# A change to a kernel

A Trainium2 kernel in raw Bass. Each change is traced through the code before it is run; then its result is given, and at the end why.

## The inputs

From the reference program:

~~~python
kernel_name = 'mk_perceiver_d1_seqx_r4_7905e2'
~~~

The reference program's inputs, by name, type and shape:

~~~text
x: float32 [2, 256, 256]
ctx_1024: float32 [2, 4096, 256]
L0_xattn_Wq: float32 [256, 256]
L0_xattn_bq: float32 [256]
L0_xattn_Wk: float32 [256, 256]
L0_xattn_bk: float32 [256]
L0_xattn_Wv: float32 [256, 256]
L0_xattn_bv: float32 [256]
L0_xattn_Wo: float32 [256, 256]
L0_xattn_bo: float32 [256]
L0_attn_W_kv: float32 [256, 64]
L0_attn_g_kv: float32 [64]
L0_attn_W_kdec: float32 [64, 256]
L0_attn_W_vdec: float32 [64, 256]
L0_attn_W_q: float32 [256, 128]
L0_attn_W_qdec: float32 [128, 256]
L0_attn_W_krope: float32 [256, 512]
L0_attn_W_qrope: float32 [128, 512]
L0_attn_W_o: float32 [256, 256]
L0_ffn_router_W: float32 [256, 8]
L0_ffn_router_b: float32 [8]
L0_ffn_W1: float32 [8, 256, 1024]
L0_ffn_b1: float32 [8, 1024]
L0_ffn_W2: float32 [8, 1024, 256]
L0_ffn_b2: float32 [8, 256]
~~~

## The kernel

This version passes the check below. Parts that the changes do not touch are left out, as marked.

~~~python
from contextlib import ExitStack
import numpy as np
import concourse.bass as bass
from concourse import mybir
F32 = mybir.dt.float32
BF16 = mybir.dt.bfloat16
ALU = mybir.AluOpType
ACT = mybir.ActivationFunctionType
AXX = mybir.AxisListType.X
P = 128
B, NQ, C = 2, 256, 256
NKV = 4096
H, D = 16, 16
TOK = B * NQ
TT = TOK // P
KT = C // P
CHUNK = 512
NCHUNK = B * NKV // CHUNK
CT = CHUNK // P
HG = 4
GROUPS = H // HG
NG = B * GROUPS
UNITS = NKV // P
QUARTERS = 4
MAXC = NKV // CHUNK
STACK = 6 * D
LN_EPS = 1e-5
E = 8
F = 1024
FT = F // P
TILES = TOK // P + E - 1
def wait_past(eng, sem, value):
    if not (isinstance(value, int) and value <= 0):
        eng.wait_ge(sem, value)
class Steps:
    def __init__(self, eng, sem):
        self.eng, self.sem, self.n, self.shift = eng, sem, 0, 0
    def mark(self, ins):
        self.n += 1
        ins.then_inc(self.sem, 1)
        return self.n + self.shift
    def link(self, ins):
        self.eng.wait_ge(self.sem, self.mark(ins))
def cross_attention(nc, top, t):
    with ExitStack() as ctx:
        def sb(name, shape, dt=F32):
            return ctx.enter_context(nc.sbuf_tensor(name, shape, dt))
        def ps(name, shape):
            return ctx.enter_context(nc.psum_tensor(name, shape, F32))
        def sem(name):
            return ctx.enter_context(nc.semaphore(name))
        x1, ident, identb = t["x1"], t["ident"], t["identb"]
        k_parts = nc.dram_tensor("k_parts", [NG, 3 * D, HG, NKV], BF16).ap()
        q_stack = nc.dram_tensor("q_stack", [NG, STACK, HG, NQ], BF16).ap()
        Q_ROWS = (0, 0, 0, 1, 1, 2)
        v_rows = nc.dram_tensor("v_rows", [NG, P, UNITS, HG, D + 1], F32).ap()
# ... lines 57 to 109 left out
        s_tc = sem("ctx_transposed_copied")
# ... lines 111 to 131 left out
        LOADS = 9
        HEAD_PAIR = 5
        head_banks = [score_b[:, 0:2, :].rearrange("p a n -> p (a n)"), score_b[:, 2:4, :].rearrange("p a n -> p (a n)")]
        def head_range(n):
            chunks, jobs = NCHUNK - 2 * HEAD_PAIR, HG * 2 * MAXC
            a = n - 2 * HEAD_PAIR
            return jobs * a // chunks, jobs * (a + 1) // chunks
        def free_job(p, base):
            return base + (p - 2 if p >= 3 else {0: -1, 1: 0, 2: -2}[p])
        HEAD_JOBS = HG * 2 * MAXC + 2
        BODY_JOBS = HEAD_JOBS + 1
        FIRST_T, LAST_T = 2, 27
        def max_jobs_at(tile):
            n, span = HG * 2 * MAXC, LAST_T - FIRST_T + 1
            a = n * max(0, min(span, tile - FIRST_T)) // span
            b = n * max(0, min(span, tile - FIRST_T + 1)) // span
            return range(a, b)
        block = ctx.enter_context(nc.Block())
        @block.gpsimd
        def _(eng):
            eng.memset(ident[:, :], 0.0).then_inc(s_pf, len(probs))
            eng.memset(identb[:, :], 0.0).then_inc(s_id, 1)
            eng.wait_ge(s_pf, len(probs))
            eng.wait_ge(s_id, 1)
            for m in (ident, identb):
                eng.affine_select(out=m[:, :], in_=m[:, :], compare_op=ALU.not_equal, fill=1.0,
                                  base=0, pattern=[[-1, P]], channel_multiplier=1).then_inc(s_id, 1)
            eng.wait_ge(s_id, 3)
            for n, v in enumerate(v_out):
                eng.memset(v[:], 1.0).then_inc(s_ones, 1)
                eng.wait_ge(s_ones, n + 1)
            for n, k in enumerate(kst):
                eng.memset(k[STACK:STACK + 2, :, :], 1.0).then_inc(s_ones, 1)
                eng.wait_ge(s_ones, n + 3)
        @block.sync
        def _(sp):
# ... lines 168 to 179 left out
            R = HG * D
# ... lines 181 to 187 left out
            HALF = NKV // CHUNK
# ... lines 189 to 199 left out
            def project(it, b, more):
                for s in range(2):
                    cn = it * 2 + s
                    n = cn + b * HALF
                    if more:
                        sp.wait_ge(s_tp, n + 1)
                        sp.dma_start(ctx_in[s][:], ctx_rows[:, bass.ds(n + 2, 1), :, :].rearrange("p o j c -> p (o j) c")).then_inc(s_ctx[s], 16)
                    store(s, n, b, cn)
            def load_queries(s, i):
                sp.dma_start(qst[s][0:STACK, :, :].rearrange("p j n -> p (j n)"),
                             q_stack[bass.ds(i, 1), :, :, :].rearrange("o p j n -> p (o j n)")).then_inc(s_q[s], 16)
            def load_keys(s, i, q):
                n = NKV // QUARTERS
                row = 0
                for part_rows in (3 * D, 2 * D, D):
                    src = k_parts[bass.ds(i, 1), 0:part_rows, :, q * n:(q + 1) * n].rearrange("o p j n -> p (o j) n")
                    sp.dma_start(kst[s][row:row + part_rows, :, q * n:(q + 1) * n], src).then_inc(s_kq[s][q], 16)
                    row += part_rows
            def load_values(s, i):
                src = v_rows[bass.ds(i, 1), :, :, :, :].rearrange("o p u h e -> p (o u h e)")
                sp.dma_start(vg[s][:].rearrange("p u h e -> p (u h e)"), src).then_inc(s_vg[s], 16)
            with sp.Fori(0, HALF // 2) as it:
                project(it, 0, True)
            sp.wait_ge(s_qst, 16 * 2 * B * len(Q_ROWS))
            for s in range(2):
                sp.wait_ge(s_ks[s], 2 * 16 * (NCHUNK // 4))
# ... lines 226 to 241 left out
            def next_group(s, i):
                for q in range(QUARTERS):
                    if q == QUARTERS - 1:
                        sp.wait_ge(s_sc, (i - 1) * UNITS)
                        load_queries(s, i)
                    sp.wait_ge(s_pf, (i - 2) * UNITS + (len(probs) + (UNITS // QUARTERS) * (q + 1)))
                    load_keys(s, i, q)
                load_values(s, i)
            with sp.Fori(1, NG // 2) as it:
                for s in range(2):
                    next_group(s, it * 2 + s)
            sp.wait_ge(t["s_aw"], 16 * len(t["attn_src"]))
        @block.scalar
        def _(act):
            act.wait_ge(s_var, 1)
            act.activation(sd[:, :, 1], sd[:, :, 0], ACT.Sqrt).then_inc(s_sd, 1)
            def copy_transposed(n, s):
                act.wait_ge(s_tp, n + 1)
                act.activation(ctxT[s][:, 0, :], banks[0][:, :], ACT.Copy).then_inc(s_tc, 1)
            def project(it, more):
                for s in range(2):
                    n = it * 2 + s
                    if more or s == 0:
                        copy_transposed(n + 1, 1 - s)
                    wait_past(act, s_kr, n)
                    for k in range(KT):
                        act.wait_ge(s_kp, n * KT + (k + 1))
                        act.activation(kf[:, k, :], banks[2 + k][:, :], ACT.Identity, bias=bk[:, k:k + 1]).then_inc(s_kf, 1)
                    act.wait_ge(s_kf, n * KT + KT)
                    wait_past(act, s_ks[s], it * 32)
                    act.activation(parts[s][:, :, 0, :], kf[:, :, :], ACT.Copy).then_inc(s_kh, 1)
                    act.wait_ge(s_vp, n + 1)
                    wait_past(act, s_vs[s], it * 16)
                    for g in range(GROUPS):
                        ins = act.activation(v_out[s][:, g, :, :, 0:D],
                                             score_a[:, :, g * HG * D:(g + 1) * HG * D].rearrange("p t (j d) -> p t j d", d=D),
                                             ACT.Copy)
                    ins.then_inc(s_vr, 1)
            act.wait_ge(s_w, LOADS * 16)
            act.wait_ge(s_ones, 4)
            copy_transposed(0, 0)
            project(0, True)
            with act.Fori(1, NCHUNK // 2 - 1) as it:
                project(it, True)
            project(NCHUNK // 2 - 1, False)
            def copy_output(i):
                act.wait_ge(s_pf, (i + 1) * UNITS + len(probs))
                act.activation(acc_s[:], acc, ACT.Copy).then_inc(s_af, 1)
            def probabilities(i, first):
                for u in range(UNITS):
                    n = i * UNITS + u
                    r = u % len(probs)
                    act.wait_ge(s_sc, n + 1)
                    act.wait_ge(s_pf, n + 1)
                    act.activation(probs[r][:].rearrange("p h n -> p (h n)"),
                                   scores[u % 2], ACT.Exp).then_inc(s_ex, 1)
                    if u == 0 and not first:
                        copy_output(i - 1)
            probabilities(0, True)
            with act.Fori(0, (NG - 2) // 2) as it:
                probabilities(it * 2 + 1, False)
                probabilities(it * 2 + 2, False)
            probabilities(NG - 1, False)
            copy_output(NG - 1)
        @block.vector
        def _(dve):
# ... lines 308 to 316 left out
            dve.wait_ge(s_v, last)
            v.tensor_scalar(sd[:, :, 0], mv[:, :, 1], LN_EPS, None, ALU.add).then_inc(s_var, 1)
            for i in range(TT):
                v.tensor_tensor(x1[:, i, :], x[:, i, :], bo[:, :], ALU.add)
            dve.wait_ge(s_sd, 1)
            st.link(v.reciprocal(sd[:, :, 0], sd[:, :, 1]))
            for i in range(TT):
                v.tensor_scalar(xn[:, i, :], x[:, i, :], mv[:, i, 0:1], sd[:, i, 0:1],
                                ALU.subtract, ALU.mult).then_inc(s_xn, 1)
            dve.wait_ge(s_xt, 1)
            for k in range(KT):
                v.tensor_copy(xT[:, k, :], banks[k][:, :]).then_inc(s_xts, 1)
            def split(src, dst, mid_sem, high):
                if high:
                    st.link(v.tensor_copy(dst[:, :, 0, :], src))
                st.link(v.tensor_tensor(rest[:], src, dst[:, :, 0, :], ALU.subtract))
                st.link(v.tensor_copy(dst[:, :, 1, :], rest[:]))
                v.tensor_tensor(dst[:, :, 2, :], rest[:], dst[:, :, 1, :], ALU.subtract).then_inc(mid_sem, 1)
            qf = xn[:].rearrange("p a c -> p (a c)").rearrange("p (k n) -> p k n", k=KT)
            dve.wait_ge(s_qp, 1)
            for k in range(KT):
                v.tensor_scalar(qf[:, k, :], banks[2 + k][:, :], bq[:, k:k + 1], D ** -0.5,
                                ALU.add, ALU.mult).then_inc(s_qf, 1)
            dve.wait_ge(s_qf, KT)
            split(qf, q3, s_qs, True)
            def copy_transposed(n, s):
                dve.wait_ge(s_tp, n + 1)
                v.tensor_copy(ctxT[s][:, 1, :], banks[1][:, :]).then_inc(s_tc, 1)
            def max_job(job, slot, k, c):
                dve.wait_ge(s_job, job + 1)
                v.reduce_max(maxes[:, k, c:c + 1], slot[:, :], AXX).then_inc(s_jd, 1)
            def make_shift(job):
                dve.wait_ge(s_jd, job)
                st.link(v.reduce_max(mrow[:], maxes[:], AXX))
                st.link(v.tensor_scalar(shift[:, :, 0], mrow[:], -1.0, None, ALU.mult))
                v.scalar_tensor_tensor(out=shift[:, :, 1], in0=mrow[:], scalar=-1.0, in1=shift[:, :, 0],
                                       op0=ALU.mult, op1=ALU.subtract).then_inc(s_sh, 1)
            def shift_job(job, slot, s, a):
                dve.wait_ge(s_job, job + 1)
                v.tensor_copy(qst[s][STACK:STACK + 2, 2 * a:2 * a + 2, :].rearrange("p h n -> p (h n)"),
                              slot[STACK:STACK + 2, :]).then_inc(s_jd, 1)
            def out_job(job, slot, i):
                dve.wait_ge(s_job, job + 1)
                dve.wait_ge(s_jd, job)
                rows = slot[:, 0:2 * P].rearrange("p (q j r) -> p q j r", q=2, j=HG)
                st.link(v.reciprocal(recip[:], rows[:, :, :, D]))
                v.tensor_tensor(o[:, :, bass.ds(i, 1), :, :].rearrange("p q o j d -> p q (o j) d"),
                                rows[:, :, :, 0:D], recip[:].unsqueeze(3).to_broadcast([P, 2, HG, D]),
                                ALU.mult).then_inc(s_jd, 1)
            PER_PAIR = 4
            def project(it, more, head=None):
# ... lines 368 to 384 left out
            def head_jobs(n, step):
                a, b = head_range(n)
                lots = [a, min(a + 5, b), min(a + 7, b), min(a + 9, b), b]
                for m in range(lots[step], lots[step + 1]):
                    max_job(m, head_banks[m % 2], m % 8, m // 8)
# ... lines 390 to 402 left out
            PER_LOOP = 6
            def group(slot_of, base, i, s, first, last):
                p = 0
                if not first:
# ... lines 407 to 432 left out
            for k in range(KT):
                v.tensor_scalar(oT[:, k, :], banks[k][:, :], bv[:, k:k + 1], None, ALU.add).then_inc(s_otc, 1)
            dve.wait_ge(s_y, 1)
            for i in range(TT):
                v.tensor_tensor(x1[:, i, :], score_a[:, i, :], x1[:, i, :], ALU.add).then_inc(t["s_x1"], 1)
        @block.tensor
        def _(pe):
# ... lines 440 to 452 left out
            def transposes(n, s, uses):
                pe.wait_ge(s_ctx[s], 16 * (uses + 1))
                wait_past(pe, s_tc, n * KT)
                for k in range(KT):
                    for j in range(CT):
                        mm = pe.transpose(banks[k][:, j * P:(j + 1) * P], ctx_in[s][:, j, k * P:(k + 1) * P], ident[:, :])
                mm.then_inc(s_tp, 1)
            def max_job(free, bank, s, m):
                k, c = m % 8, m // 8
                if free is not None:
                    pe.wait_ge(s_jd, free)
                pe.matmul(bank, qst[s][0:STACK, k // 2, (k % 2) * P:(k % 2 + 1) * P],
                          kst[s][0:STACK, k // 2, c * CHUNK:(c + 1) * CHUNK], start=True, stop=True).then_inc(s_job, 1)
            def project(it, more, head=False):
                for s in range(2):
                    n = it * 2 + s
                    todo = list(range(*head_range(n))) if head else []
                    def head_job():
                        if todo:
                            m = todo.pop(0)
                            if m == 0:
                                pe.wait_ge(s_q[0], 16)
                            if m % 16 == 0:
                                pe.wait_ge(s_kq[0][m // 16], 48)
                            max_job(m - 1 if m >= 2 else None, head_banks[m % 2], 0, m)
                    if more or s == 0:
                        transposes(n + 1, 1 - s, it + s)
                    pe.wait_ge(s_tc, n * KT + KT)
                    wait_past(pe, s_kf, n * KT)
                    for h in range(KT):
# ... lines 483 to 504 left out
            def shift_job(free, slot, a):
                pe.wait_ge(s_jd, free)
                for m in range(4):
                    mm = pe.matmul(slot[STACK:STACK + 2, m * P:(m + 1) * P], shift[:, 4 * a + m, :],
                                   identb[:, :], start=True, stop=True)
                mm.then_inc(s_job, 1)
            def out_job(free, slot, copied):
                pe.wait_ge(s_jd, free)
                pe.wait_ge(s_af, copied)
                for q in range(2):
                    mm = pe.transpose(slot[:, q * P:(q + 1) * P], acc_s[:, q * P:(q + 1) * P], ident[:, :])
                mm.then_inc(s_job, 1)
            def unit_scores(s, n, u):
                if n is not None:
                    pe.wait_ge(s_ex, n - 1)
                for j in range(HG):
                    mm = pe.matmul((score_a, score_b)[u % 2][:, j, :], kst[s][:, j, u * P:(u + 1) * P],
                                   qst[s][:, j, :], start=True, stop=True)
                mm.then_inc(s_sc, 1)
            def unit_values(s, n, u):
                pe.wait_ge(s_ex, n + 1)
                for j in range(HG):
                    mm = pe.matmul(acc[32 * j:32 * j + D + 1, :], vg[s][:, u, j, :], probs[u % len(probs)][:, j, :],
                                   start=(u == 0), stop=(u == UNITS - 1))
                mm.then_inc(s_pf, 1)
            def group(slot_of, base, free, i, s, uses, first, last):
                p = 0
                for u in range(UNITS):
# ... lines 533 to 535 left out
                    elif not last:
                        if u + 2 == UNITS:
                            pe.wait_ge(s_jd, base + p)
                        unit_scores(1 - s, n + 2, u + 2 - UNITS)
                    if u == 0:
# ... lines 541 to 568 left out
            for u in range(2):
                unit_scores(0, None, u)
            group(lambda p: side[(p + 2) % 3], HEAD_JOBS, lambda p: HEAD_JOBS + p - 2, 0, 0, 0, True, False)
            with pe.Fori(0, (NG - 2) // 2) as it:
                base = it * (2 * BODY_JOBS) + 2 * HEAD_JOBS
                group(lambda p: side[p % 3], base, lambda p: free_job(p, base), it * 2 + 1, 1, it, False, False)
                group(lambda p: side[(BODY_JOBS + p) % 3], base + BODY_JOBS, lambda p: base + (BODY_JOBS + p - 2),
                      it * 2 + 2, 0, it + 1, False, False)
            base = 2 * HEAD_JOBS + (NG - 2) * BODY_JOBS
            group(lambda p: side[p % 3], base, lambda p: free_job(p, base), NG - 1, 1, (NG - 2) // 2, False, True)
            out_job(base, side[1], NG)
            pe.wait_ge(s_jd, base + 2)
            for k in range(KT):
                for i in range(TT):
                    b, q = i // 2, i % 2
                    rows = o[:, q, b * GROUPS + 2 * k:b * GROUPS + 2 * k + 2, :, :].rearrange("p g j d -> p (g j d)")
                    mm = pe.transpose(banks[k][:, i * P:(i + 1) * P], rows, ident[:, :])
            mm.then_inc(s_ot, 1)
            pe.wait_ge(s_otc, KT)
            for i in range(TT):
                for k in range(KT):
                    mm = pe.matmul(score_a[:, i, :], oT[:, k, i * P:(i + 1) * P], wo[:, k, :],
                                   start=(k == 0), stop=(k == KT - 1))
            mm.then_inc(s_y, 1)
def latent_attention(nc, t):
    T = NQ
    RQ, RK, RD = 128, 64, 32
    HS = 64
    HD = RD + D
    PAIRS = H // 2
    SCALE = float(1.0 / np.sqrt(np.float32(HD)))
    with ExitStack() as ctx:
        def sb(name, shape, dt=F32):
            return ctx.enter_context(nc.sbuf_tensor(name, shape, dt))
        def sem(name):
            return ctx.enter_context(nc.semaphore(name))
        units = [(b, q, g) for b in range(B) for g in range(H // HG) for q in range(2)]
        x1, ident = t["x1"], t["ident"]
        w = t["attn_w"]
        stats = sb("a_stats", [P, TT, 6])
        mv = sb("a_mv", [P, TT, 2])
        sd = sb("a_sd", [P, TT, 2])
        xn = sb("a_xn", [P, TT, C])
        xT = sb("a_xT", [P, KT, TOK])
        qcT = sb("qcT", [RQ, TOK])
        kv = sb("kv", [P, TT, RK])
        kv2 = sb("kv2", [P, TT, RK])
        ms = sb("ms", [P, TT])
        rms = sb("rms", [P, TT])
        kvT = sb("kvT", [RK, TOK])
        rot = sb("rot", [P, 2, H, RD])
        q_rows = sb("q_rows", [P, TT, H, HS])
        k_rows = sb("k_rows", [P, TT, H, HS])
        v_rows = sb("va_rows", [P, TT, C])
        qT = sb("qT", [P, PAIRS, TOK])
        kT = sb("kT", [P, PAIRS, TOK])
        mask = sb("mask", [P, 2, T])
        zeros = sb("zeros", [P, C])
        sm = [sb(f"sm{i}", [P, HG, T]) for i in range(2)]
        pr = [sb(f"pr{i}", [P, HG, T]) for i in range(2)]
        prT = [sb(f"prT{i}", [P, HG, 2, P]) for i in range(2)]
        top = sb("a_top", [P, 2, HG])
        ntop = sb("a_ntop", [P, 2, HG])
        total = sb("a_total", [P, len(units), HG])
        rtot = sb("a_rtot", [P, len(units), HG])
        at = xn
        atT = xT
        pairs = [ctx.enter_context(nc.psum_tensor(f"a_bank{i}", [P, 2, 512], F32)) for i in range(4)]
        vbank = [pairs[i // 2][:, i % 2, :] for i in range(4)]
        abank = [pairs[2 + i // 2][:, i % 2, :] for i in range(4)]
        s_st = sem("a_steps")
        s_var = sem("a_variance_ready")
        s_sd = sem("a_deviation_ready")
        s_xn = sem("a_normed_ready")
        s_vw = sem("a_vector_bank_written")
        s_vr = sem("a_vector_bank_read")
        s_aw = sem("a_scalar_bank_written")
        s_ar = sem("a_scalar_bank_read")
        s_ms = sem("a_mean_square_ready")
        s_rms = sem("a_rms_ready")
        s_kvn = sem("a_latent_normed")
        s_pad = sem("a_padding_ready")
        s_qr = sem("a_query_rotated")
        s_qr2 = sem("a_query_content_copied")
        s_kr = sem("a_key_rotated")
        s_s = sem("a_scores_ready")
        s_sm = sem("a_scores_masked")
        s_nt = sem("a_maxima_ready")
        s_p = sem("a_probs_ready")
        s_t = sem("a_probs_transposed")
        s_tc = sem("a_probs_transposed_copied")
        s_o = sem("a_output_ready")
        s_on = sem("a_output_normed")
        s_ot = sem("a_out_transposed")
        s_otc = sem("a_out_transposed_copied")
        s_y = sem("a_out_product")
        NU = len(units)
        block = ctx.enter_context(nc.Block())
        @block.sync
        def _(sp):
            for dst, src in t["ffn_small"]:
                sp.dma_start(dst, src).then_inc(t["s_fw"], 16)
            for e in range(E):
                sp.dma_start(t["b2"][:, e, :], t["b2_in"][e, :].partition_broadcast(P)).then_inc(t["s_fw"], 16)
                sp.dma_start(t["w2"][:, e * FT:(e + 1) * FT, :], t["w2_in"][e, :, :].rearrange("(f p) c -> p f c", p=P)).then_inc(t["s_fw"], 16)
            sp.wait_ge(s_pad, 5)
            sp.dma_start(t["slots"].rearrange("(t p) c -> p t c", p=P),
                         zeros[:].unsqueeze(1).to_broadcast([P, TILES, C])).then_inc(t["s_zero"], 16)
            sp.wait_ge(t["s_fw"], 16 * t["n_fw"])
            sp.wait_ge(t["s_zero"], 16)
        @block.gpsimd
        def _(eng):
            eng.memset(q_rows[:], 0.0).then_inc(s_pad, 1)
            eng.memset(k_rows[:], 0.0).then_inc(s_pad, 1)
            eng.memset(mask[:], 0.0).then_inc(s_pad, 1)
            eng.wait_ge(s_pad, 3)
            eng.affine_select(out=mask[:], in_=mask[:], compare_op=ALU.is_ge, fill=-3.0e38,
                              base=0, pattern=[[P, 2], [-1, T]], channel_multiplier=1).then_inc(s_pad, 1)
            eng.memset(zeros[:], 0.0).then_inc(s_pad, 1)
        @block.vector
        def _(dve):
            st = Steps(dve, s_st)
            v = nc.vector
            job = [0]
            def vjob():
                job[0] += 1
                dve.wait_ge(s_vw, job[0])
                return vbank[(job[0] - 1) % 4]
            for i in range(TT):
                last = st.mark(v.bn_stats(stats[:, i, :], x1[:, i, :]))
            dve.wait_ge(s_st, last)
            for i in range(TT):
                last = st.mark(v.bn_aggr(mv[:, i, :], stats[:, i, :]))
            dve.wait_ge(s_st, last)
            v.tensor_scalar(sd[:, :, 0], mv[:, :, 1], LN_EPS, None, ALU.add).then_inc(s_var, 1)
            dve.wait_ge(s_sd, 1)
            st.link(v.reciprocal(sd[:, :, 0], sd[:, :, 1]))
            for i in range(TT):
                v.tensor_scalar(xn[:, i, :], x1[:, i, :], mv[:, i, 0:1], sd[:, i, 0:1],
                                ALU.subtract, ALU.mult).then_inc(s_xn, 1)
            for k in range(KT):
                v.tensor_copy(xT[:, k, :], vjob()).then_inc(s_vr, 1)
            bank = vjob()
            v.tensor_copy(kv[:].rearrange("p a c -> p (a c)"), bank[:, 0:TT * RK]).then_inc(s_vr, 1)
            dve.wait_ge(s_vr, job[0])
            st.link(v.tensor_tensor(kv2[:], kv[:], kv[:], ALU.mult))
            st.link(v.reduce_sum(ms[:], kv2[:], AXX))
            v.tensor_scalar(rms[:], ms[:], 1.0 / RK, 1e-6, ALU.mult, ALU.add).then_inc(s_ms, 1)
            dve.wait_ge(s_pad, 4)
            def rotate(rows, i, done):
                bank = vjob().rearrange("p (h d) -> p h d", d=RD)
                cos = w["cos"][:, i % 2, :].unsqueeze(1)
                sin = w["sin"][:, i % 2, :].unsqueeze(1)
                h2 = RD // 2
                if job[0] > 4:
                    dve.wait_ge(s_st, st.n)
                a = st.mark(v.tensor_tensor(rot[:, 0, :, :], bank, cos.to_broadcast([P, H, RD]), ALU.mult))
                v.tensor_tensor(rot[:, 1, :, 0:h2], bank[:, :, h2:RD], sin[:, :, 0:h2].to_broadcast([P, H, h2]), ALU.mult).then_inc(s_st, 1)
                st.n += 1
                v.tensor_tensor(rot[:, 1, :, h2:RD], bank[:, :, 0:h2], sin[:, :, h2:RD].to_broadcast([P, H, h2]), ALU.mult).then_inc(s_vr, 1)
                dve.wait_ge(s_vr, job[0])
                dve.wait_ge(s_st, st.n)
                v.tensor_tensor(rows[:, i, :, 0:RD], rot[:, 0, :, :], rot[:, 1, :, :], ALU.add).then_inc(done, 1)
                dve.wait_ge(done, i + 1)
            for i in range(TT):
                rotate(k_rows, i, s_kr)
            dve.wait_ge(s_rms, 1)
            st.link(v.reciprocal(ms[:], rms[:]))
            v.tensor_tensor(kv2[:], kv[:], ms[:].unsqueeze(2).to_broadcast([P, TT, RK]), ALU.mult).then_inc(s_kvn, 1)
            for i in range(TT):
                rotate(q_rows, i, s_qr)
            bank = vjob()
            v.tensor_scalar(kvT[:], bank[0:RK, :], w["g"][:, 0:1], None, ALU.mult).then_inc(s_vr, 1)
            for i in range(TT):
                for h in range(2):
                    v.tensor_copy(qT[:, 4 * h:4 * h + 4, i * P:(i + 1) * P],
                                  vjob().rearrange("p (a n) -> p a n", a=4)).then_inc(s_vr, 1)
            def maxima(u):
                b, q, g = units[u]
                n = P * (q + 1)
                dve.wait_ge(s_s, u + 1)
                if u >= 2:
                    dve.wait_ge(s_p, u - 1)
                rows = pairs[u % 2][:].rearrange("p a (c n) -> p c a n", c=2)
                masks = mask[:, q, 0:n].unsqueeze(1).unsqueeze(1).to_broadcast([P, 2, 2, n])
                v.tensor_tensor(sm[u % 2][:].rearrange("p (c a) n -> p c a n", c=2)[:, :, :, 0:n], rows[:, :, :, 0:n],
                                masks, ALU.add).then_inc(s_sm, 1)
                dve.wait_ge(s_sm, u + 1)
                st.link(v.reduce_max(top[:, u % 2, :], sm[u % 2][:, :, 0:n], AXX))
                v.tensor_scalar(ntop[:, u % 2, :], top[:, u % 2, :], -SCALE, None, ALU.mult).then_inc(s_nt, 1)
            def norm(u):
                b, q, g = units[u]
                dve.wait_ge(s_o, u + 1)
                st.link(v.reciprocal(rtot[:, u, :], total[:, u, :]))
                i = 2 * b + q
                v.tensor_tensor(at[:, i, g * HG * D:(g + 1) * HG * D].rearrange("p (j d) -> p j d", d=D),
                                abank[2 + u % 2][:, 0:HG * D].rearrange("p (j d) -> p j d", d=D),
                                rtot[:, u, :].unsqueeze(2).to_broadcast([P, HG, D]), ALU.mult).then_inc(s_on, 1)
            maxima(0)
            maxima(1)
            for u in range(NU):
                norm(u)
                if u + 2 < NU:
                    maxima(u + 2)
            dve.wait_ge(s_ot, 1)
            for k in range(KT):
                v.tensor_copy(atT[:, k, :], vbank[k]).then_inc(s_otc, 1)
            dve.wait_ge(s_y, 1)
            for i in range(TT):
                v.tensor_tensor(x1[:, i, :], pairs[1 + i // 2][:].rearrange("p a c -> p (a c)")[:, (i % 2) * C:(i % 2 + 1) * C],
                                x1[:, i, :], ALU.add).then_inc(t["s_x2"], 1)
        @block.scalar
        def _(act):
            job = [0]
            def ajob():
                job[0] += 1
                act.wait_ge(s_aw, job[0])
                return abank[(job[0] - 1) % 4]
            act.wait_ge(s_var, 1)
            act.activation(sd[:, :, 1], sd[:, :, 0], ACT.Sqrt).then_inc(s_sd, 1)
            act.activation(qcT[:], ajob(), ACT.Copy).then_inc(s_ar, 1)
            act.wait_ge(s_ms, 1)
            act.activation(rms[:], rms[:], ACT.Sqrt).then_inc(s_rms, 1)
            act.wait_ge(s_pad, 4)
            for i in range(TT):
                bank = ajob()
                act.activation(q_rows[:, i, :, RD:HD], bank[:, 0:C].rearrange("p (h d) -> p h d", d=D), ACT.Copy).then_inc(s_qr2, 1)
                act.activation(k_rows[:, i, :, RD:HD], bank[:, C:2 * C].rearrange("p (h d) -> p h d", d=D), ACT.Copy).then_inc(s_ar, 1)
                act.activation(v_rows[:, i, :], ajob()[:, 0:C], ACT.Copy).then_inc(s_ar, 1)
            for i in range(TT):
                for h in range(2):
                    act.activation(kT[:, 4 * h:4 * h + 4, i * P:(i + 1) * P],
                                   ajob().rearrange("p (a n) -> p a n", a=4), ACT.Copy).then_inc(s_ar, 1)
            def probabilities(u):
                b, q, g = units[u]
                n = P * (q + 1)
                act.wait_ge(s_nt, u + 1)
                if u >= 2:
                    act.wait_ge(s_t, u - 1)
                for j in range(HG):
                    ins = act.activation(pr[u % 2][:, j, 0:n], sm[u % 2][:, j, 0:n], ACT.Exp, bias=ntop[:, u % 2, j:j + 1],
                                         scale=SCALE, accum_out=total[:, u, j:j + 1])
                ins.then_inc(s_p, 1)
            def copy_probs(u):
                b, q, g = units[u]
                act.wait_ge(s_t, u + 1)
                if u >= 2:
                    act.wait_ge(s_o, u - 1)
                act.activation(prT[u % 2][:, :, 0:q + 1, :],
                               pairs[2][:].rearrange("p a c -> p (a c)").rearrange("p (j k n) -> p j k n", j=HG, k=2)[:, :, 0:q + 1, :],
                               ACT.Copy).then_inc(s_tc, 1)
            probabilities(0)
            for u in range(NU):
                if u + 1 < NU:
                    probabilities(u + 1)
                copy_probs(u)
        @block.tensor
        def _(pe):
            nv, na = [0], [0]
            def vring():
                nv[0] += 1
                if nv[0] > 4:
                    pe.wait_ge(s_vr, nv[0] - 4)
                return vbank[(nv[0] - 1) % 4]
            def aring():
                na[0] += 1
                if na[0] > 4:
                    pe.wait_ge(s_ar, na[0] - 4)
                return abank[(na[0] - 1) % 4]
            pe.wait_ge(s_xn, TT)
            for k in range(KT):
                bank = vring()
                for i in range(TT):
                    mm = pe.transpose(bank[:, i * P:(i + 1) * P], xn[:, i, k * P:(k + 1) * P], ident[:, :])
                mm.then_inc(s_vw, 1)
            pe.wait_ge(s_vr, KT)
# ... lines 845 to 860 left out
            for i in range(TT):
                pe.matmul(vring(), qcT[:, i * P:(i + 1) * P], w["wqr"][:, :], start=True, stop=True).then_inc(s_vw, 1)
            pe.wait_ge(s_kvn, 1)
            bank = vring()
            for i in range(TT):
                mm = pe.transpose(bank[0:RK, i * P:(i + 1) * P], kv2[:, i, :], ident[:, :])
            mm.then_inc(s_vw, 1)
            pe.wait_ge(s_vr, nv[0])
            for i in range(TT):
                bank = aring()
                pe.matmul(bank[:, 0:C], qcT[:, i * P:(i + 1) * P], w["wqd"][:, :], start=True, stop=True)
                pe.matmul(bank[:, C:2 * C], kvT[:, i * P:(i + 1) * P], w["wkd"][:, :], start=True, stop=True).then_inc(s_aw, 1)
                pe.matmul(aring()[:, 0:C], kvT[:, i * P:(i + 1) * P], w["wvd"][:, :], start=True, stop=True).then_inc(s_aw, 1)
            for i in range(TT):
                pe.wait_ge(s_qr, i + 1)
                pe.wait_ge(s_kr, i + 1)
                pe.wait_ge(s_qr2, i + 1)
                pe.wait_ge(s_ar, 3 + 2 * i)
                for h in range(2):
                    for rows, ring, s in ((q_rows, vring, s_vw), (k_rows, aring, s_aw)):
                        bank = ring()
                        for a in range(4):
                            c = 2 * (4 * h + a)
                            mm = pe.transpose(bank[:, a * P:(a + 1) * P],
                                              rows[:, i, c:c + 2, :].rearrange("p h d -> p (h d)"), ident[:, :])
                        mm.then_inc(s, 1)
            pe.wait_ge(s_vr, nv[0])
            pe.wait_ge(s_ar, na[0])
            def unit_scores(u):
                b, q, g = units[u]
                n = P * (q + 1)
                i = 2 * b + q
                if u >= 2:
                    pe.wait_ge(s_sm, u - 1)
                for j in range(HG):
                    h = g * HG + j
                    r = HS * (h % 2)
                    mm = pe.matmul(pairs[u % 2][:, j % 2, (j // 2) * T:(j // 2) * T + n],
                                   qT[r:r + HD, h // 2, i * P:(i + 1) * P], kT[r:r + HD, h // 2, b * T:b * T + n],
                                   start=True, stop=True)
                mm.then_inc(s_s, 1)
            def unit_transposes(u):
                b, q, g = units[u]
                pe.wait_ge(s_p, u + 1)
                if u >= 1:
                    pe.wait_ge(s_tc, u)
                for j in range(HG):
                    for k in range(q + 1):
                        c = (2 * j + k) * P
                        mm = pe.transpose(pairs[2][:].rearrange("p a c -> p (a c)")[:, c:c + P],
                                          pr[u % 2][:, j, k * P:(k + 1) * P], ident[:, :])
                mm.then_inc(s_t, 1)
            def unit_values(u):
                b, q, g = units[u]
                pe.wait_ge(s_tc, u + 1)
                if u >= 2:
                    pe.wait_ge(s_on, u - 1)
                for j in range(HG):
                    for k in range(q + 1):
                        h = g * HG + j
                        mm = pe.matmul(abank[2 + u % 2][:, j * D:(j + 1) * D], prT[u % 2][:, j, k, :],
                                       v_rows[:, 2 * b + k, h * D:(h + 1) * D], start=(k == 0), stop=(k == q))
                mm.then_inc(s_o, 1)
            unit_scores(0)
            unit_scores(1)
            unit_transposes(0)
            for u in range(NU):
                if u + 2 < NU:
                    unit_scores(u + 2)
                if u + 1 < NU:
                    unit_transposes(u + 1)
                unit_values(u)
            pe.wait_ge(s_on, NU)
            for k in range(KT):
                for i in range(TT):
                    mm = pe.transpose(vbank[k][:, i * P:(i + 1) * P], at[:, i, k * P:(k + 1) * P], ident[:, :])
            mm.then_inc(s_ot, 1)
            pe.wait_ge(s_otc, KT)
            for i in range(TT):
                for k in range(KT):
                    mm = pe.matmul(pairs[1 + i // 2][:].rearrange("p a c -> p (a c)")[:, (i % 2) * C:(i % 2 + 1) * C],
                                   atT[:, k, i * P:(i + 1) * P], w["wo"][:, k, :], start=(k == 0), stop=(k == KT - 1))
            mm.then_inc(s_y, 1)
def expert_layer(nc, t, out):
    with ExitStack() as ctx:
        def sb(name, shape, dt=F32):
            return ctx.enter_context(nc.sbuf_tensor(name, shape, dt))
        def ps(name, shape):
            return ctx.enter_context(nc.psum_tensor(name, shape, F32))
        def sem(name):
            return ctx.enter_context(nc.semaphore(name))
        x2, ident, w2, b1, b2, rw, rb, cst = (t[n] for n in ("x1", "ident", "w2", "b1", "b2", "rw", "rb", "cst"))
        slots, y_slots = t["slots"], nc.dram_tensor("y_slots", [TILES * P, C], F32).ap()
        stats = sb("f_stats", [P, TT, 6])
# ... lines 955 to 972 left out
        before = sb("before", [P, E, E])
# ... lines 974 to 987 left out
        bank = [ps(f"f_bank{i}", [P, 512]) for i in range(2)]
# ... lines 989 to 1018 left out
        def expert_of(eng, tile):
            return eng.value_load(expert_i[0:1, bass.ds(tile, 1)], min_val=0, max_val=E - 1)
        @block.gpsimd
        def _(eng):
            eng.memset(onesb[:], 1.0).then_inc(s_tri, 1)
            eng.wait_ge(s_tri, 1)
            eng.affine_select(out=upper[:], in_=onesb[:], compare_op=ALU.is_gt, fill=0.0,
                              base=0, pattern=[[1, P]], channel_multiplier=-1).then_inc(s_tri, 1)
            eng.wait_ge(s_slot, 1)
            eng.wait_ge(t["s_zero"], 16)
            for i in range(TT):
                eng.indirect_dma_start(slots, bass.IndirectOffsetOnAxis(ap=slot_u[:, i:i + 1], axis=0), xn[:, i, :], None).then_inc(s_sc, 16)
            for i in range(2):
                eng.wait_ge(s_yo[i], 16 * ((TILES + 1 - i) // 2))
            for i in range(TT):
                eng.indirect_dma_start(yg[:, i, :], None, y_slots, bass.IndirectOffsetOnAxis(ap=slot_u[:, i:i + 1], axis=0)).then_inc(s_yg, 16)
        @block.sync
        def _(sp):
            def load_w1(s, tile):
                e = expert_of(sp, tile)
                sp.dma_start(w1[s][:], t["w1_in"][bass.ds(e, 1), :, :].rearrange("o (k p) n -> p (o k) n", p=P)).then_inc(s_w1[s], 16)
            def store(s, tile):
                sp.wait_ge(s_ys, tile + 1)
                sp.dma_start(y_slots[bass.ds(tile * P, P), :], ys[s][:]).then_inc(s_yo[s], 16)
            sp.wait_ge(s_te, 1)
            for i in range(2):
                load_w1(i, i)
            sp.wait_ge(s_sc, 16 * TT)
            sp.dma_start(xs[:], slots.rearrange("(t p) c -> p t c", p=P)).then_inc(s_xs, 16)
            with sp.Fori(0, (TILES - 3) // 2) as it:
                for s in range(2):
                    tile = it * 2 + s
                    sp.wait_ge(s_h, tile + 1)
                    load_w1(s, tile + 2)
                    store(s, tile)
            sp.wait_ge(s_h, TILES - 2)
            load_w1(0, TILES - 1)
            for n in range(TILES - 3, TILES):
                store(n % 2, n)
            sp.wait_ge(s_f, TT)
            sp.dma_start(out.rearrange("b (q p) c -> p (b q) c", p=P), x2[:]).then_inc(s_out, 16)
            sp.wait_ge(s_out, 16)
        @block.vector
        def _(dve):
# ... lines 1063 to 1069 left out
            dve.wait_ge(s_st, last)
            v.tensor_scalar(sd[:, :, 0], mv[:, :, 1], LN_EPS, None, ALU.add).then_inc(s_var, 1)
            dve.wait_ge(s_sd, 1)
            st.link(v.reciprocal(sd[:, :, 0], sd[:, :, 1]))
            for i in range(TT):
                v.tensor_scalar(xn[:, i, :], x2[:, i, :], mv[:, i, 0:1], sd[:, i, 0:1],
                                ALU.subtract, ALU.mult).then_inc(s_xn, 1)
            dve.wait_ge(s_xt, 1)
            for k in range(KT):
# ... lines 1079 to 1118 left out
            def tile_rows(s, tile, used):
                e = expert_of(dve, tile)
                dve.wait_ge(s_y, tile + 1)
                wait_past(dve, s_yo[s], 16 * used)
                v.tensor_tensor(ys[s][:].unsqueeze(1), yp[s][:].unsqueeze(1), b2[:, bass.ds(e, 1), :], ALU.add).then_inc(s_ys, 1)
            dve.wait_ge(s_te, 1)
            for s in range(2):
# ... lines 1126 to 1131 left out
            for i in range(TT):
                v.scalar_tensor_tensor(out=x2[:, i, :], in0=yg[:, i, :], scalar=gate[:, i:i + 1], in1=x2[:, i, :],
                                       op0=ALU.mult, op1=ALU.add).then_inc(s_f, 1)
        @block.scalar
        def _(act):
            act.wait_ge(s_var, 1)
            act.activation(sd[:, :, 1], sd[:, :, 0], ACT.Sqrt).then_inc(s_sd, 1)
            act.wait_ge(s_ls, 1)
            act.activation(ex[:], less[:], ACT.Exp).then_inc(s_ex, 1)
            def hidden(s, tile):
                e = expert_of(act, tile)
                act.wait_ge(s_h, tile + 1)
                for f in range(FT):
                    act.activation(hT[s][:, f, :], hp[s][:, f, :], ACT.Relu,
                                   bias=b1[:, bass.ds(e * FT + f, 1)]).then_inc(s_hr, 1)
            act.wait_ge(s_te, 1)
            with act.Fori(0, (TILES - 1) // 2) as it:
                for s in range(2):
                    hidden(s, it * 2 + s)
            hidden(0, TILES - 1)
        @block.tensor
        def _(pe):
# ... lines 1154 to 1184 left out
            def hidden(s, tile, uses):
                pe.wait_ge(s_w1[s], 16 * (uses + 1))
                wait_past(pe, s_hr, (tile - 1) * FT)
                for f in range(FT):
                    for k in range(KT):
                        mm = pe.matmul(hp[s][:, f, :], w1[s][:, k, f * P:(f + 1) * P],
                                       xsT[:, bass.ds(tile, 1), k, :].rearrange("p o n -> p (o n)"),
                                       start=(k == 0), stop=(k == KT - 1))
                mm.then_inc(s_h, 1)
            def rows(s, tile):
                e = expert_of(pe, tile)
                if not isinstance(tile, int) or tile >= 2:
                    pe.wait_ge(s_ys, tile - 1)
                for f in range(FT):
                    pe.wait_ge(s_hr, tile * FT + (f + 1))
                    mm = pe.matmul(yp[s][:], hT[s][:, f, :], w2[:, bass.ds(e * FT + f, 1), :].rearrange("p o c -> p (o c)"),
                                   start=(f == 0), stop=(f == FT - 1))
                mm.then_inc(s_y, 1)
# ... lines 1203 to 1214 left out
def build(nc, a, out):
    with ExitStack() as ctx:
        def sb(name, shape, dt=F32):
            return ctx.enter_context(nc.sbuf_tensor(name, shape, dt))
        t = {"x1": sb("x1", [P, TT, C]), "ident": sb("ident", [P, P]), "identb": sb("identb", [P, P], BF16),
             "s_x1": ctx.enter_context(nc.semaphore("x1_ready")),
             "s_x2": ctx.enter_context(nc.semaphore("x2_ready")),
             "s_aw": ctx.enter_context(nc.semaphore("attention_weights_in")),
# ... lines 1223 to 1234 left out
        at = 0
# ... lines 1236 to 1245 left out
        t["s_fw"] = ctx.enter_context(nc.semaphore("expert_weights_in"))
        t["s_zero"] = ctx.enter_context(nc.semaphore("slots_zeroed"))
        t["n_fw"] = len(small) + 2 * E
        t["slots"] = nc.dram_tensor("slots", [TILES * P, C], F32).ap()
# ... lines 1250 to 1254 left out
TABLES = (("fall", E), ("fill", TT), ("lower", E * E), ("tile", TILES))
def routing_tables():
    return np.concatenate([np.arange(E, 0, -1), np.arange(TT) * P, np.tril(np.ones((E, E)), -1).ravel(),
                           np.arange(TILES)]).astype(np.float32)
def rope_tables():
    dim = 32
    inv_freq = 1.0 / 10000.0 ** (np.arange(0, dim, 2, dtype=np.float32) / dim)
    freqs = np.outer(np.arange(NQ, dtype=np.float32), inv_freq)
    cos, sin = np.cos(freqs), np.sin(freqs)
    lay = lambda a: np.ascontiguousarray(a.reshape(2, P, dim).transpose(1, 0, 2).astype(np.float32))
    return lay(np.concatenate([cos, cos], -1)), lay(np.concatenate([-sin, sin], -1))
_TRANSPOSED = ("L0_xattn_Wq", "L0_xattn_Wk", "L0_xattn_Wv", "L0_xattn_Wo")
_BY_CHANNEL = ("L0_xattn_bq", "L0_xattn_bk", "L0_xattn_bv")
_BY_GROUP = ("L0_xattn_Wq", "L0_xattn_bq", "L0_xattn_Wk", "L0_xattn_bk")
_INS = ["x", "ctx_1024", "L0_xattn_Wq", "L0_xattn_bq", "L0_xattn_Wk", "L0_xattn_bk", "L0_xattn_Wv", "L0_xattn_bv",
# ... lines 1270 to 1272 left out
def kernel(**inputs):
# ... lines 1274 to 1277 left out
    for name in _INS:
# ... lines 1279 to 1287 left out
        aps[name] = nc.dram_tensor("in_" + name, arr.shape, mybir.dt.from_np(arr.dtype), kind="ExternalInput").ap()
    for name, arr in zip(("cos", "sin", "tables"), (*rope_tables(), routing_tables())):
        arrays["in_" + name] = arr
        aps[name] = nc.dram_tensor("in_" + name, arr.shape, F32, kind="ExternalInput").ap()
    out = nc.dram_tensor("out_0", (B, NQ, C), F32, kind="ExternalOutput").ap()
# ... lines 1293 to 1296 left out
~~~

## The check

Each version is built for the chip and then run in the instruction-level simulator with its race detector on. The run must end, and the outputs must be finite and agree with the reference within bounds. A version can fail by a data race, a semaphore race, a deadlock, NaN or inf, wrong values, a read of memory that it has not written, or a refusal by the build. The simulator fills memory that was never written with NaN and refuses most reads of bytes that still belong to an earlier tile. The race detector takes semaphore waits and drains, with what follows from them, as order. Queue order serves between TensorE's matmuls and transposes, except in the row-tile case below; on another engine it does not order a compute instruction's write after an earlier compute instruction's read, whatever the distance. It also counts as data races, when nothing orders them, two engines on one PSUM bank and 32-partition quadrant, reads included; two matmuls from different row tiles of one tiling mode into one bank and quadrant; and two Pool instructions in which different Q7 cores both read or both write the same 16 partitions, the cores being counted from each operand's start partition. A wait on an engine's compute instruction covers its earlier compute instructions. Most reads of SBUF or PSUM bytes last written under another tensor's name are refused, padding included.

## Change 1, to the kernel above

~~~diff
--- before.py
+++ after.py
@@ -603,7 +603,7 @@
         def sem(name):
             return ctx.enter_context(nc.semaphore(name))
         units = [(b, q, g) for b in range(B) for g in range(H // HG) for q in range(2)]
-        x1, ident = t["x1"], t["ident"]
+        x1, ident, identb = t["x1"], t["ident"], t["identb"]
         w = t["attn_w"]
         stats = sb("a_stats", [P, TT, 6])
         mv = sb("a_mv", [P, TT, 2])
@@ -622,15 +622,14 @@
         v_rows = sb("va_rows", [P, TT, C])
         qT = sb("qT", [P, PAIRS, TOK])
         kT = sb("kT", [P, PAIRS, TOK])
-        mask = sb("mask", [P, 2, T])
+        diag = sb("diag", [P, P], BF16)
         zeros = sb("zeros", [P, C])
-        sm = [sb(f"sm{i}", [P, HG, T]) for i in range(2)]
         pr = [sb(f"pr{i}", [P, HG, T]) for i in range(2)]
         prT = [sb(f"prT{i}", [P, HG, 2, P]) for i in range(2)]
         top = sb("a_top", [P, 2, HG])
         ntop = sb("a_ntop", [P, 2, HG])
-        total = sb("a_total", [P, len(units), HG])
-        rtot = sb("a_rtot", [P, len(units), HG])
+        total = sb("a_total", [P, TT, H])
+        rtot = sb("a_rtot", [P, TT, H])
         at = xn
         atT = xT
         pairs = [ctx.enter_context(nc.psum_tensor(f"a_bank{i}", [P, 2, 512], F32)) for i in range(4)]
@@ -652,7 +651,6 @@
         s_qr2 = sem("a_query_content_copied")
         s_kr = sem("a_key_rotated")
         s_s = sem("a_scores_ready")
-        s_sm = sem("a_scores_masked")
         s_nt = sem("a_maxima_ready")
         s_p = sem("a_probs_ready")
         s_t = sem("a_probs_transposed")
@@ -680,10 +678,10 @@
         def _(eng):
             eng.memset(q_rows[:], 0.0).then_inc(s_pad, 1)
             eng.memset(k_rows[:], 0.0).then_inc(s_pad, 1)
-            eng.memset(mask[:], 0.0).then_inc(s_pad, 1)
+            eng.memset(diag[:], 0.0).then_inc(s_pad, 1)
             eng.wait_ge(s_pad, 3)
-            eng.affine_select(out=mask[:], in_=mask[:], compare_op=ALU.is_ge, fill=-3.0e38,
-                              base=0, pattern=[[P, 2], [-1, T]], channel_multiplier=1).then_inc(s_pad, 1)
+            eng.affine_select(out=diag[:], in_=diag[:], compare_op=ALU.is_ge, fill=-3.0e38,
+                              base=0, pattern=[[-1, P]], channel_multiplier=1).then_inc(s_pad, 1)
             eng.memset(zeros[:], 0.0).then_inc(s_pad, 1)
         @block.vector
         def _(dve):
@@ -750,26 +748,32 @@
                 if u >= 2:
                     dve.wait_ge(s_p, u - 1)
                 rows = pairs[u % 2][:].rearrange("p a (c n) -> p c a n", c=2)
-                masks = mask[:, q, 0:n].unsqueeze(1).unsqueeze(1).to_broadcast([P, 2, 2, n])
-                v.tensor_tensor(sm[u % 2][:].rearrange("p (c a) n -> p c a n", c=2)[:, :, :, 0:n], rows[:, :, :, 0:n],
-                                masks, ALU.add).then_inc(s_sm, 1)
-                dve.wait_ge(s_sm, u + 1)
-                st.link(v.reduce_max(top[:, u % 2, :], sm[u % 2][:, :, 0:n], AXX))
+                st.link(v.reduce_max(top[:, u % 2, :].rearrange("p (c a) -> p c a", a=2), rows[:, :, :, 0:n], AXX))
                 v.tensor_scalar(ntop[:, u % 2, :], top[:, u % 2, :], -SCALE, None, ALU.mult).then_inc(s_nt, 1)
-            def norm(u):
+            def copy_probs(u):
                 b, q, g = units[u]
-                dve.wait_ge(s_o, u + 1)
-                st.link(v.reciprocal(rtot[:, u, :], total[:, u, :]))
-                i = 2 * b + q
-                v.tensor_tensor(at[:, i, g * HG * D:(g + 1) * HG * D].rearrange("p (j d) -> p j d", d=D),
-                                abank[2 + u % 2][:, 0:HG * D].rearrange("p (j d) -> p j d", d=D),
-                                rtot[:, u, :].unsqueeze(2).to_broadcast([P, HG, D]), ALU.mult).then_inc(s_on, 1)
+                dve.wait_ge(s_t, u + 1)
+                if u >= 2:
+                    dve.wait_ge(s_o, u - 1)
+                v.tensor_copy(prT[u % 2][:, :, 0:q + 1, :],
+                              pairs[2][:].rearrange("p a c -> p (a c)").rearrange("p (j k n) -> p j k n", j=HG, k=2)[:, :, 0:q + 1, :]).then_inc(s_tc, 1)
+            def norm(b):
+                dve.wait_ge(s_o, (b + 1) * (NU // B))
+                st.link(v.reciprocal(rtot[:, 2 * b:2 * b + 2, :], total[:, 2 * b:2 * b + 2, :]))
+                for q in range(2):
+                    i = 2 * b + q
+                    v.tensor_tensor(at[:, i, :].rearrange("p (h d) -> p h d", d=D),
+                                    pairs[3][:, q, b * C:(b + 1) * C].rearrange("p (h d) -> p h d", d=D),
+                                    rtot[:, i, :].unsqueeze(2).to_broadcast([P, H, D]), ALU.mult).then_inc(s_on, 1)
             maxima(0)
             maxima(1)
             for u in range(NU):
-                norm(u)
+                copy_probs(u)
                 if u + 2 < NU:
                     maxima(u + 2)
+                if u == NU // B + 2:
+                    norm(0)
+            norm(1)
             dve.wait_ge(s_ot, 1)
             for k in range(KT):
                 v.tensor_copy(atT[:, k, :], vbank[k]).then_inc(s_otc, 1)
@@ -799,29 +803,18 @@
                 for h in range(2):
                     act.activation(kT[:, 4 * h:4 * h + 4, i * P:(i + 1) * P],
                                    ajob().rearrange("p (a n) -> p a n", a=4), ACT.Copy).then_inc(s_ar, 1)
-            def probabilities(u):
+            for u in range(NU):
                 b, q, g = units[u]
                 n = P * (q + 1)
                 act.wait_ge(s_nt, u + 1)
                 if u >= 2:
                     act.wait_ge(s_t, u - 1)
                 for j in range(HG):
-                    ins = act.activation(pr[u % 2][:, j, 0:n], sm[u % 2][:, j, 0:n], ACT.Exp, bias=ntop[:, u % 2, j:j + 1],
-                                         scale=SCALE, accum_out=total[:, u, j:j + 1])
+                    h = g * HG + j
+                    c = (j // 2) * T
+                    ins = act.activation(pr[u % 2][:, j, 0:n], pairs[u % 2][:, j % 2, c:c + n], ACT.Exp, bias=ntop[:, u % 2, j:j + 1],
+                                         scale=SCALE, accum_out=total[:, 2 * b + q, h:h + 1])
                 ins.then_inc(s_p, 1)
-            def copy_probs(u):
-                b, q, g = units[u]
-                act.wait_ge(s_t, u + 1)
-                if u >= 2:
-                    act.wait_ge(s_o, u - 1)
-                act.activation(prT[u % 2][:, :, 0:q + 1, :],
-                               pairs[2][:].rearrange("p a c -> p (a c)").rearrange("p (j k n) -> p j k n", j=HG, k=2)[:, :, 0:q + 1, :],
-                               ACT.Copy).then_inc(s_tc, 1)
-            probabilities(0)
-            for u in range(NU):
-                if u + 1 < NU:
-                    probabilities(u + 1)
-                copy_probs(u)
         @block.tensor
         def _(pe):
             nv, na = [0], [0]
@@ -891,13 +884,15 @@
                 n = P * (q + 1)
                 i = 2 * b + q
                 if u >= 2:
-                    pe.wait_ge(s_sm, u - 1)
+                    pe.wait_ge(s_p, u - 1)
                 for j in range(HG):
                     h = g * HG + j
                     r = HS * (h % 2)
-                    mm = pe.matmul(pairs[u % 2][:, j % 2, (j // 2) * T:(j // 2) * T + n],
-                                   qT[r:r + HD, h // 2, i * P:(i + 1) * P], kT[r:r + HD, h // 2, b * T:b * T + n],
-                                   start=True, stop=True)
+                    pe.matmul(pairs[u % 2][:, j % 2, (j // 2) * T:(j // 2) * T + n],
+                              qT[r:r + HD, h // 2, i * P:(i + 1) * P], kT[r:r + HD, h // 2, b * T:b * T + n],
+                              start=True, stop=False)
+                    c = (j // 2) * T + q * P
+                    mm = pe.matmul(pairs[u % 2][:, j % 2, c:c + P], identb[:, :], diag[:], start=False, stop=True)
                 mm.then_inc(s_s, 1)
             def unit_transposes(u):
                 b, q, g = units[u]
@@ -913,12 +908,10 @@
             def unit_values(u):
                 b, q, g = units[u]
                 pe.wait_ge(s_tc, u + 1)
-                if u >= 2:
-                    pe.wait_ge(s_on, u - 1)
                 for j in range(HG):
                     for k in range(q + 1):
                         h = g * HG + j
-                        mm = pe.matmul(abank[2 + u % 2][:, j * D:(j + 1) * D], prT[u % 2][:, j, k, :],
+                        mm = pe.matmul(pairs[3][:, q, b * C + h * D:b * C + (h + 1) * D], prT[u % 2][:, j, k, :],
                                        v_rows[:, 2 * b + k, h * D:(h + 1) * D], start=(k == 0), stop=(k == q))
                 mm.then_inc(s_o, 1)
             unit_scores(0)
@@ -930,7 +923,7 @@
                 if u + 1 < NU:
                     unit_transposes(u + 1)
                 unit_values(u)
-            pe.wait_ge(s_on, NU)
+            pe.wait_ge(s_on, TT)
             for k in range(KT):
                 for i in range(TT):
                     mm = pe.transpose(vbank[k][:, i * P:(i + 1) * P], at[:, i, k * P:(k + 1) * P], ident[:, :])
~~~

### Trace

1. Hunks in the diff's order.
 - `identb` is taken from `t`.
 - `mask` becomes `diag` [P, P] BF16; the `sm` buffers go; `total` and `rtot` become [P, TT, H].
 - Semaphore `s_sm` goes.
 - GpSimd: memset and `affine_select` now act on `diag`, pattern `[[-1, P]]`.
 - Vector: `maxima` reduces straight from `pairs[u % 2]`; `copy_probs` moves here from Scalar; `norm` is now per batch `b`, reading `pairs[3][:, q, b*C:(b+1)*C]`; `norm(0)` runs at `u == NU // B + 2`, `norm(1)` at the end.
 - Scalar: Exp reads `pairs[u % 2]`, accumulating into `total[:, 2 * b + q, h:h + 1]`; its `copy_probs` goes.
 - Tensor: score groups gain an `identb` x `diag` matmul and wait on `s_p`; `unit_values` writes `pairs[3][:, q, b*C+h*D...]` and loses its `s_on` wait; the last wait on `s_on` is >= TT.

2. `diag` and `identb`. GpSimd brings `s_pad` to 3 with three memsets, waits for 3, and the select makes 4. It keeps 0 where p - n >= 0 and fills -3.0e38 elsewhere, a finite BF16 value. Does TensorE read `diag` only after that? DVE waits `s_pad` >= 4 before `rotate`, and TensorE waits `s_qr` >= i + 1, which follows. `identb` lives in `build`'s stack and is filled in `cross_attention`, whose `affine_select` on it already uses BF16. Both new operands are in SBUF and both are BF16. Written first, and legal.

3. Mask arithmetic. The product is out[m, n] = diag[m, n], added at `c = (j // 2) * T + q * P`, width 128. For q=0 this covers columns 0..127 of the head's slot, for q=1 columns 128..255, the diagonal block in both cases. The score matmul has `start=True`, so it clears the bank's bits and sets those of its n columns; the mask matmul with `start=False` then adds. For j=2 the start clears bits of bank 0 again, but the j=0 group has closed and its data stays. The sums are right.

4. Row tiles. Does the mask matmul race with a score matmul? Scores use K=48 at r=0 or 64; odd j goes to bank 1, even j to bank 0, so the two 64-row tiles never share a bank. The mask matmul has K=128 and takes the whole array, a different tiling mode from the 64-row one; the check counts different row tiles of one mode. On the printed rule no conflict follows.

5. Score banks, `pairs[0]` and `pairs[1]`. For u=2 TensorE waits `s_p` >= 1, so Exp of unit 0 has finished reading. Exp(u) waits `s_nt` >= u+1, after the reduce and its `st.link`. DVE's reduce waits `s_s` >= u+1. Thus TensorE, DVE and ScalarE take turns on each pair. Middle trip u=9: TensorE waits `s_p` >= 8, which is unit 7, the previous user of pair 1. The output `top` viewed as (c a) has j = 2c + a, which matches bank a = j%2 and half c = j//2. `top` and `ntop` slots are reused behind `s_p` >= u-1. This rotation holds.

6. `pairs[2]`. Transposes(u) wait `s_tc` >= u, so the DVE copy of u-1 has ended; the copy waits `s_t` >= u+1. `prT[u % 2]` is rewritten after `s_o` >= u-1, that is after values(u-2). `pr[u % 2]` is rewritten after `s_t` >= u-1. Order is kept through all 16 units.

7. Deadlock. DVE per trip: copy(u), maxima(u+2). Copy(0) needs transposes(0), which need probs(0), which need maxima(0). Maxima(2) needs scores(2), which need `s_p` >= 1. Values(0) needs `s_tc` >= 1. `norm(0)` needs `s_o` >= 8, while copy(10) has already needed 9. `norm(1)` needs 16, and TensorE's last wait on `s_on` is >= 4, given by two norms of two instructions each. No cycle appears.

8. `pairs[3]`, one bank per q. NU = 16 and NU // B = 8. Units run b, g, q: u=8 is b=1 g=0 q=0, u=9 is g=0 q=1, u=10 is g=1 q=0, u=11 is g=1 q=1. Batch 0 occupies columns 0..255 of each bank and batch 1 columns 256..511, so both batches share both banks. Accumulation within a bank is one group at a time, k inner, so no partial sum is lost. The question is whether `norm(0)`'s reads are ordered against values of units 8 and later, now that `pe.wait_ge(s_on, u - 1)` is gone.

9. What precedes `norm(0)` on DVE: copy(10), maxima(12), then its own `s_o` >= 8.
 - Values(8): copy(10) waits `s_o` >= 9, so it is finished.
 - Values(9): TensorE's trip u=10 issues scores(12), transposes(11), values(10). Maxima(12) waits `s_s` >= 13, given by scores(12), which comes after values(9) in the TensorE stream; a wait covers earlier instructions of the engine. Finished.
 - Values(10): issued after scores(12) and transposes(11), so `s_s` >= 13 does not cover it, and `s_o` >= 8 needs no more than unit 7. It is not ordered before `norm(0)`.

10. Is values(10) held until after `norm(0)`? Its wait is `s_tc` >= 11, satisfied by copy(10), which DVE runs before maxima(12) and `norm(0)`. Transposes(11) before it waits `s_p` >= 12 and `s_tc` >= 11; probs(11) needs maxima(11), run in DVE's trip u=9. None of these needs `s_on`. So values(10) is free to run while DVE reads.

11. The two accesses: values(10) writes `pairs[3][:, 0, 256 + 64 ... 256 + 127]` over 128 partitions; `norm(0)` at q=0 reads `pairs[3][:, 0, 0:256]` over 128 partitions. The columns are disjoint, but the bank and all four quadrants are the same. The Trainium skill's PSUM page says two engines at once on one bank and quadrant raise `PSUM_COLLISION` even at different addresses. Values(11) waits `s_tc` >= 12, and copy(11) follows `norm(0)` on DVE, so that one is ordered; the hole is exactly unit 10.

12. Remaining places. `norm(1)` waits `s_o` >= 16, so TensorE is finished with the banks, and the final transposes wait `s_on` >= 4. `total` rows 0 and 1 are complete once `s_o` >= 8, since values follow Exp. The final output product writes `pairs[1]` and `pairs[2]` after `s_otc`. All ordered.

13. Weighing: the arithmetic and the slot rotations hold, and no hang is found. The one fault is the unordered DVE read in `norm(0)` against TensorE's values(10) in bank 0 of `pairs[3]`. The missing order is present on every schedule, since no semaphore path links the two. The forecast is a data race of the PSUM bank kind.

Verdict before the run: it fails with a data race (chance of passing: 6 in 100).

### Result

The version failed with a data race.

~~~text
PsumBankConflict: PSUM bank conflict (core 0): DVE READ(a_bank3) and the earlier PE WRITE(a_bank3) both use PSUM bank 6, partitions 0-31, and nothing orders them: the earlier instruction is PE instruction #3338 and engine DVE is only synchronized with PE instructions through #3326.
Prior Instruction I-5692 :  PE Matmult out=[dt.float32@a_bank3_set+368:[[1024, 128], [1, 16]]] in=[dt.float32@va_rows_set+624:[[1024, 128], [1, 16]], dt.float32@prT0_set+768:[[1024, 128], [1, 128]]] start_tensor_calc=True stop_tensor_calc=True tile_size=(128, 128) tile_position=(0, 0)  update:S[a_output_ready]++1
Current Instruction I-5060 : DVE TensorTensor wait:S[a_steps]>=42 out=[dt.float32@a_xn_set:[[1024, 128], [1, 256]]] in=[dt.float32@a_bank3_set:[[1024, 128], [1, 256]], dt.float32@a_rtot_set:[[64, 128], [1, 16], [0, 16]]] op=AluOpType.mult  update:S[a_output_normed]++1
~~~

## Trying a fix

Steps 9 to 11 found it. The write at `a_bank3` +368, from `prT0`, is head 7 of values(10), PE #3338. DVE is synchronized only through #3326, scores(12): eight transposes and three value matmuls separate them. The `u == NU // B + 2` placement needs `s_o` to reach 11.

~~~diff
--- before.py
+++ after.py
@@ -773,4 +773,5 @@
                     maxima(u + 2)
                 if u == NU // B + 2:
+                    dve.wait_ge(s_o, u + 1)
                     norm(0)
             norm(1)
~~~

`s_o` >= 11 puts values(10) before both reads of `norm(0)`. Values(11) and later wait for `s_tc` >= 12, whose copy follows `norm(0)` on DVE. The new risk is a deadlock, but values(10) needs only copy(10), scores(12) and transposes(11), and the maxima behind those have already been issued. The remaining risk is a later fault, in `norm(1)` or the final product, that the first one hid; both look ordered. Chance of passing: 92 in 100.

The patched version passed the check.

The pass confirms that the conflict at `norm(0)` is gone and that the added wait does not deadlock; the patched version was not run on a chip. The patch cures the fault. It gives up the overlap of `norm(0)` with values(10), holding DVE until unit 10 is finished, and keeps the whole change. A `pe.wait_ge(s_on, 2)` before `unit_values(10)` is another place, which no run tested.

## Why change 1 failed

The rule that decides is in the message and on the Trainium skill's PSUM page: two engines on one bank and quadrant collide even at disjoint columns. By that page a chip would be harmed when the accesses overlap in time, with an error and wrong read data. Before the change, `pe.wait_ge(s_on, u - 1)` held each `abank[2 + u % 2]` until its `norm` had read it.

The trace in hindsight. Steps 9 to 11 decided it, and they hold: "`s_s` >= 13 does not cover it" and "the hole is exactly unit 10". Step 11's ordering of unit 11 also holds, and the patch relies on it, since it adds a wait for unit 10 alone. The patched version keeps the mask matmul, the score rotation on `s_p`, and the DVE `copy_probs` unaltered, which settles the doubts of steps 3 to 7 for the simulator. No deciding step rested on left-out lines.

To carry over. When a change drops a per-unit wait and lets several units share a PSUM bank, check each delayed read against the writes of later units by bank and 32-partition quadrant, not by columns, and count how far the reader's last wait reaches into the TensorE stream.
